# A change to a kernel

A Trainium2 kernel in raw Bass. Each change is traced through the code before it is run; then its result is given, and at the end why.

## The inputs

From the reference program:

~~~python
kernel_name = 'mk_gnn_resnorm_d4_gnn_r16_1fafc5'
~~~

The reference program's inputs, by name, type and shape:

~~~text
x: float32 [3125, 96]
src: int32 [53125]
dst: int32 [53125]
edge_attr_32: float32 [53125, 32]
L1_gnn_W1_msg: float32 [96, 96]
L1_gnn_W1_edge: float32 [32, 96]
L1_gnn_W1_root: float32 [96, 96]
L1_gnn_b1: float32 [96]
L1_gnn_W2_msg: float32 [96, 96]
L1_gnn_W2_edge: float32 [32, 96]
L1_gnn_W2_root: float32 [96, 96]
L1_gnn_b2: float32 [96]
L3_gnn_W1: float32 [96, 96]
L3_gnn_b1: float32 [96]
L3_gnn_gn_weight: float32 [96]
L3_gnn_gn_bias: float32 [96]
L3_gnn_gn_mean_scale: float32 [96]
L3_gnn_W2: float32 [96, 96]
L3_gnn_b2: float32 [96]
~~~

## The kernel

This version passes the check below. Parts that the changes do not touch are left out, as marked.

~~~python
import concourse.bass as bass
from concourse import mybir
from contextlib import ExitStack
F32 = mybir.dt.float32
F16 = mybir.dt.float16
BF16 = mybir.dt.bfloat16
I32 = mybir.dt.int32
ALU = mybir.AluOpType
ACT = mybir.ActivationFunctionType
X_AXIS = mybir.AxisListType.X
N, F, DE, E = 3125, 96, 32, 53125
P = 125
T = N // P
C = E // P
# ... lines 15 to 17 left out
K = 128
W = 25
S = P // W
NW = N // W
WK = -(-E // (NW * K))
WIN = WK * K
HOTW = T * W + 1
ATW = N + 3
BLK = 4
BANK = 512
G = 5
GE = G * P
HB = 5
EPS = 1e-5
class Chain:
    def __init__(self, eng, sem):
        self.eng, self.sem, self.n = eng, sem, 0
    def __call__(self, ins):
        self.n += 1
        ins.then_inc(self.sem, 1)
        self.eng.wait_ge(self.sem, self.n)
def build(nc, x, src, dst, src_cols, ea_t, w, out):
    top = ExitStack()
    with top:
        def keep(name, shape, dt):
            return top.enter_context(nc.sbuf_tensor(name, shape, dt))
        def sem(name):
            return top.enter_context(nc.semaphore(name))
        at = keep("counts", [P, T, ATW], F16)
        ident = keep("ident", [128, 128], F32)
        ident16 = keep("ident16", [P, 2, P], F16)
        dinv = keep("dinv", [P, T], F32)
        dinv_lo = keep("dinv_lo", [P, T], F32)
        dsqrt = keep("dsqrt", [P, T], F32)
        has_in = keep("has_in", [P, T], F32)
        end_idx = keep("end_idx", [P, T], I32)
        start_f = keep("start_f", [1, T], F32)
        ev_d = nc.dram_tensor("edge_values", (E + WIN, 3), F32).ap()
        mask_d = nc.dram_tensor("segment_mask", (1, E), BF16).ap()
        y_d = nc.dram_tensor("messages", (N, 2 * F), F16).ap()
        root_d = nc.dram_tensor("root_parked", (N, F), F32).ap()
        scan_d = nc.dram_tensor("running_max", (E, F), F32).ap()
        ctx = dict(nc=nc, sem=sem, at=at, ident=ident, ident16=ident16, dinv=dinv, dinv_lo=dinv_lo, dsqrt=dsqrt, has_in=has_in,
# ... lines 61 to 66 stand in the diff
        with ExitStack() as st:
            hs = hop_state(ctx, st, "l0")
            hops(ctx, "l0", hs, xs, 1.0, 0.0, 0, 2, norm=xs)
        node_product(ctx, "c1w", xs, "W1_msg", "W1_root", "b1")
        edge_conv(ctx, "c1", src_cols, ea_t, "W1_edge")
        with ExitStack() as st:
            c1 = st.enter_context(nc.sbuf_tensor("c1", [P, T, F], F32))
            conv_result(ctx, "c1r", c1, None)
            node_product(ctx, "c2w", c1, "W2_msg", "W2_root", "b2")
        edge_conv(ctx, "c2", src_cols, ea_t, "W2_edge")
        with ExitStack() as st:
            c2 = st.enter_context(nc.sbuf_tensor("c2", [P, T, F], F32))
            conv_result(ctx, "c2r", c2, xs)
        with ExitStack() as st:
            hs = hop_state(ctx, st, "l2")
            h = hs["uf"]
            hops(ctx, "l2", hs, xs, 0.9, 0.1, 7, 2, norm=xs)
            node_product(ctx, "g1w", xs, "g_W1", hs=hs)
            hops(ctx, "g1", hs, h, 1.0, 0.0, 0, 1, bias="g_b1")
            node_product(ctx, "g2w", h, "g_W2", hs=hs, graph_norm=True)
            hops(ctx, "g2", hs, h, 1.0, 0.0, 0, 1, bias="g_b2", norm=xs, out=out)
def bc(ap, n):
    return ap.unsqueeze(2).to_broadcast([ap.shape[0], ap.shape[1], n])
def node_view(dram):
    return dram.rearrange("(t p) f -> p t f", p=P)
def build_counts(c, src, dst, xs, x):
    nc = c["nc"]
    with ExitStack() as st:
        def sb(name, shape, dt):
            return st.enter_context(nc.sbuf_tensor(name, shape, dt))
        tab = dict(iota=sb("iota", [K, HOTW], F16), wbase=sb("wbase", [K, NW], F32), start_i=sb("start_i", [1, NW], I32))
        with ExitStack() as s1:
            edge_values(c, s1, src, dst, tab, xs, x)
        with ExitStack() as s1:
            table_rounds(c, s1, tab)
def edge_values(c, st, src, dst, tab, xs, x):
    nc, sem, ident = c["nc"], c["sem"], c["ident"]
    def sb(name, shape, dt):
        return st.enter_context(nc.sbuf_tensor(name, shape, dt))
    di, si, pv = sb("di", [P, C], I32), sb("si", [P, C], I32), sb("pv", [P, 1], I32)
    ev = sb("ev", [P, C, 3], F32)
    dstf, srcf, pvf = sb("dstf", [P, C], F32), sb("srcf", [P, C], F32), sb("pvf", [P, 1], F32)
    tile16, sub16 = sb("tile16", [P, C], F16), sb("sub16", [P, C], F16)
    tmp, neq = sb("tmp", [P, C], F32), sb("neq", [P, C], F32)
    mask = sb("mask", [P, C], BF16)
    pidx, fidx = sb("pidx", [K, 1], F32), sb("fidx", [K, K], F32)
# ... lines 113 to 119 left out
    before = sb("before", [P, S, NW], F32)
    hist = sb("hist", [P, S], F32)
    pad = sb("pad", [K, 3 * WK], F32)
    ps = st.enter_context(nc.psum_tensor("hist_ps", [128, BANK], F32))
    ps2 = st.enter_context(nc.psum_tensor("start_ps", [128, BANK], F32))
    s_dst, s_src, s_prev, s_iota, s_ch = (sem(f"k_{n}") for n in ("dst", "src", "prev", "iota", "chain"))
    s_ev, s_mask, s_hot, s_hist, s_part, s_start, s_store = (
        sem(f"k_{n}") for n in ("ev", "mask", "hot", "hist", "part", "start", "store"))
    dst_v, src_v = (a.rearrange("(p c) -> p c", p=P) for a in (dst, src))
    ev_flat = c["ev_d"].rearrange("e a -> (e a)")
    with nc.Block() as block:
        @block.sync
        def _(sp):
            sp.dma_start(di[:, :], dst_v).then_inc(s_dst, 16)
            sp.dma_start(si[:, :], src_v).then_inc(s_src, 16)
            sp.dma_start(xs[:, :, :], node_view(x)).then_inc(c["x_loaded"], 16)
            sp.wait_ge(s_ev, 1)
            sp.dma_start(ev_flat[0:3 * E].rearrange("(p c) -> p c", p=P), ev[:, :, :].rearrange("p c a -> p (c a)")).then_inc(s_store, 16)
            sp.dma_start(ev_flat[3 * E:3 * (E + WIN)].rearrange("(p c) -> p c", p=K), pad[:, :]).then_inc(s_store, 16)
            sp.wait_ge(s_mask, 1)
            sp.dma_start(c["mask_d"].rearrange("o (p c) -> (o p) c", p=P), mask[:, :]).then_inc(s_store, 16)
            sp.wait_ge(s_store, 48)
            sp.wait_ge(c["x_loaded"], 16)
        @block.scalar
        def _(act):
            act.wait_ge(s_iota, 1)
            with nc.allow_non_contiguous_dma(reason="the last dst of each partition, single values"):
                act.dma_start(pv[1:P, 0:1], dst_v[0:P - 1, C - 1:C]).then_inc(s_prev, 16)
            act.wait_ge(s_prev, 16)
        @block.gpsimd
        def _(pool):
            pool.memset(pv[:, :], -1).then_inc(s_iota, 1)
            pool.iota(i25[:, :], pattern=[[1, T]], base=0, channel_multiplier=0,
                      allow_small_or_imprecise_dtypes=True).then_inc(s_iota, 1)
            pool.iota(pidx[:, :], pattern=[[0, 1]], base=0, channel_multiplier=1,
                      allow_small_or_imprecise_dtypes=True).then_inc(s_iota, 1)
            pool.iota(fidx[:, :], pattern=[[1, K]], base=0, channel_multiplier=0,
                      allow_small_or_imprecise_dtypes=True).then_inc(s_iota, 1)
            pool.iota(tab["iota"][:, :], pattern=[[1, HOTW]], base=0, channel_multiplier=0,
                      allow_small_or_imprecise_dtypes=True).then_inc(s_iota, 1)
            pool.iota(tab["wbase"][:, :], pattern=[[W, NW]], base=0, channel_multiplier=0,
                      allow_small_or_imprecise_dtypes=True).then_inc(s_iota, 1)
        @block.vector
        def _(v):
# ... lines 164 to 168 left out
            v.wait_ge(s_iota, 4)
# ... lines 170 to 178 left out
            v.wait_ge(s_dst, 16)
            ch(v.tensor_copy(dstf[:, :], di[:, :]))
            tile_of(tmp[:, :], dstf[:, :], P)
            ch(v.tensor_copy(tile16[:, :], tmp[:, :]))
            v.tensor_tensor(hot_t[:, :, :], bc(tile16[:, :], T), i25[:, :].unsqueeze(1).to_broadcast([P, C, T]), ALU.is_equal)
            ch(v.scalar_tensor_tensor(tmp[:, :], tmp[:, :], -float(P), dstf[:, :], ALU.mult, ALU.add))
            tile_of(tmp[:, :], tmp[:, :], W)
            ch(v.tensor_copy(sub16[:, :], tmp[:, :]))
            v.tensor_tensor(hot_s[:, :, :], bc(sub16[:, :], S), i25[:, 0:S].unsqueeze(1).to_broadcast([P, C, S]),
                            ALU.is_equal).then_inc(s_hot, 1)
            v.wait_ge(s_src, 16)
            v.tensor_copy(ev[:, :, 2], dstf[:, :])
            ch(v.tensor_copy(srcf[:, :], si[:, :]))
            tile_of(tmp[:, :], srcf[:, :], P)
            v.scalar_tensor_tensor(ev[:, :, 1], tmp[:, :], -float(P), srcf[:, :], ALU.mult, ALU.add)
            v.scalar_tensor_tensor(ev[:, :, 0], tmp[:, :], float(W), dstf[:, :], ALU.mult, ALU.add).then_inc(s_ev, 1)
            v.wait_ge(s_hist, 1)
            ch(v.tensor_tensor(pair[:, :, :], ps[0:P, 0:G * S].rearrange("p (b s) -> p b s", s=S), same[:, :, :], ALU.mult))
            v.reduce_sum(hist[:, :], pair[:, :, :].rearrange("p b s -> p s b"), X_AXIS).then_inc(s_part, 1)
            v.wait_ge(s_start, 1)
            v.tensor_copy(tab["start_i"][:, :], ps2[0:1, 0:NW])
            v.tensor_copy(c["start_f"][:, :], ps2[0:1, 0:NW].rearrange("o (t s) -> o t s", s=S)[:, :, 0])
            v.wait_ge(s_prev, 16)
            ch(v.tensor_copy(pvf[:, :], pv[:, :]))
            v.tensor_tensor(neq[:, 1:C], dstf[:, 1:C], dstf[:, 0:C - 1], ALU.not_equal)
            ch(v.tensor_tensor(neq[:, 0:1], dstf[:, 0:1], pvf[:, :], ALU.not_equal))
            v.tensor_scalar(mask[:, :], neq[:, :], NEG, None, ALU.mult).then_inc(s_mask, 1)
        @block.tensor
        def _(pe):
            pe.wait_ge(s_hot, 1)
            for g in range(C // G):
                last = pe.matmul(ps[0:P, 0:G * S], hot_t[:, g * G:(g + 1) * G, :].rearrange("p c t -> p (c t)"),
                                 hot_s[:, g * G:(g + 1) * G, :].rearrange("p c s -> p (c s)"),
                                 start=(g == 0), stop=(g == C // G - 1))
            last.then_inc(s_hist, 1)
            pe.wait_ge(s_part, 1)
            for b in range(S):
                last = pe.matmul(ps2[0:1, 0:NW], hist[:, b:b + 1], before[:, b, :], start=(b == 0), stop=(b == S - 1))
            last.then_inc(s_start, 1)
def table_rounds(c, st, tab):
    nc, sem, at, iota, wbase, start_i = c["nc"], c["sem"], c["at"], tab["iota"], tab["wbase"], tab["start_i"]
    def sb(name, shape, dt):
        return st.enter_context(nc.sbuf_tensor(name, shape, dt))
# ... lines 222 to 240 stand in the diff
                for q in mine:
                    eng.wait_ge(s_win[q], 16 * t)
                    eng.sem_inc(s_gate, 1)
# ... lines 244 to 319 stand in the diff
                pool.iota(pidx[:, :], pattern=[[0, 1]], base=0, channel_multiplier=1,
                          allow_small_or_imprecise_dtypes=True).then_inc(s_iota, 1)
                pool.iota(fidx[:, :], pattern=[[1, P]], base=0, channel_multiplier=0,
# ... lines 323 to 335 stand in the diff
            def _(act):
                act.wait_ge(s_sq, 1)
                act.activation(root[:, :], loops[:, :], ACT.Sqrt).then_inc(s_root, 1)
# ... lines 339 to 351 stand in the diff
                flat = at[:, :, :].rearrange("p t d -> p (t d)")
                for k in range(T):
                    a = flat[:, k * (ATW + P):k * (ATW + P) + P]
                    v.tensor_tensor(a, a, ident[0:P, 0:P], ALU.add)
                v.wait_ge(s_root, 1)
                ch(v.reciprocal(y[:, :], root[:, :]))
                ch(v.tensor_tensor(e[:, :], y[:, :], y[:, :], ALU.mult))
                ch(v.tensor_tensor(e[:, :], e[:, :], loops[:, :], ALU.mult))
                ch(v.tensor_scalar(e[:, :], e[:, :], -0.5, 1.5, ALU.mult, ALU.add))
                ch(v.tensor_tensor(c["dinv"][:, :], y[:, :], e[:, :], ALU.mult))
                v.tensor_scalar(c["dinv_lo"][:, :], c["dinv"][:, :], LO, None, ALU.mult)
                v.tensor_copy(c["ident16"][:, 0, :], ident[0:P, 0:P])
                v.tensor_scalar(c["ident16"][:, 1, :], ident[0:P, 0:P], 1.0 / LO, None, ALU.mult)
                v.scalar_tensor_tensor(c["dsqrt"][:, :], loops[:, :], 1.0 / LO, c["dinv"][:, :], ALU.mult, ALU.mult)
                v.wait_ge(s_end, 1)
                ch(v.tensor_scalar(e[:, :], ps2[0:P, 0:T], 1.0, 0.0, ALU.subtract, ALU.max))
                v.tensor_copy(c["end_idx"][:, :], e[:, :])
def row_vector(c, name, n):
    return c["w"][name].rearrange("(o f) -> o f", o=1).to_broadcast([n, F])
def hop_state(c, st, tag):
    nc = c["nc"]
    def sb(name, shape, dt):
        return st.enter_context(nc.sbuf_tensor(f"{tag}_{name}", shape, dt))
    wide = sb("wide", [P, N], F32)
    return dict(u=[sb("u0", [P, T, 2 * F], F16), sb("u1", [P, T, 2 * F], F16)], uf=sb("uf", [P, T, F], F32),
                wide=wide, xa=wide[:, 0:T * F].rearrange("p (t f) -> p t f", f=F), clo=sb("clo", [P, HB, F], F32),
                cf=sb("cf", [P, T], F32), cl=sb("cl", [P, T], F32))
class RowNorm:
    def __init__(self, c, st, tag, xs, sq, n=G):
        self.c, self.xs, self.n = c, xs, n
        nc = c["nc"]
        self.sq = sq
        self.mean, self.var, self.y, self.e = (
            st.enter_context(nc.sbuf_tensor(f"{tag}_{k}", [P, n], F32)) for k in ("mean", "var", "y", "e"))
        self.s_mid, self.s_sq, self.s_var, self.s_root = (c["sem"](f"{tag}_{k}") for k in ("mid", "sq", "var", "root"))
        self.groups = 0
    def vector(self, v, ch, g, h):
        x = self.xs[:, g * self.n:(g + 1) * self.n, :]
        sq = self.sq
        mean, var, y, e = (a[:, :] for a in (self.mean, self.var, self.y, self.e))
        ch(v.tensor_tensor(x, x, h, ALU.add))
        ch(v.reduce_sum(mean, x, X_AXIS))
        ch(v.tensor_scalar(mean, mean, 1.0 / F, None, ALU.mult))
        v.tensor_tensor(x, x, bc(mean, F), ALU.subtract).then_inc(self.s_mid, 1)
        v.wait_ge(self.s_sq, g + 1)
        ch(v.reduce_sum(var, sq, X_AXIS))
        v.tensor_scalar(var, var, 1.0 / F, EPS, ALU.mult, ALU.add).then_inc(self.s_var, 1)
        v.wait_ge(self.s_root, g + 1)
# ... lines 400 to 402 left out
    def scalar(self, act, g):
        act.wait_ge(self.s_mid, g + 1)
        act.activation(self.sq, self.xs[:, g * self.n:(g + 1) * self.n, :], ACT.Square).then_inc(self.s_sq, 1)
        act.wait_ge(self.s_var, g + 1)
        act.activation(self.y[:, :], self.var[:, :], ACT.Sqrt).then_inc(self.s_root, 1)
# ... lines 408 to 412 left out
def hops(c, tag, h, x0, keep, teleport, pairs, tail, norm=None, bias=None, out=None):
    nc, sem, at = c["nc"], c["sem"], c["at"]
    u, uf, xa, clo, cf, cl = (h[n] for n in ("u", "uf", "xa", "clo", "cf", "cl"))
    NG = T // G
    with ExitStack() as st:
        ps = st.enter_context(nc.psum_tensor(f"{tag}_ps", [128, HB, BANK], F32))
        s_ch, s_pre, s_prehi, s_b = (sem(f"{tag}_{n}") for n in ("ch", "pre", "prehi", "b"))
        s_pe, s_clo, s_w, s_uf, s_hi, s_u = (sem(f"{tag}_{n}") for n in ("pe", "clo", "w", "uf", "hi", "u"))
        s_out, s_stored = sem(f"{tag}_out"), sem(f"{tag}_stored")
# ... lines 422 to 432 left out
        with nc.Block() as block:
            @block.gpsimd
            def _(pool):
                pool.sem_inc(s_w, HB)
            @block.sync
            def _(sp):
                if bias:
                    sp.dma_start(b_sb[:, :], row_vector(c, bias, P)).then_inc(s_b, 16)
                if out is not None:
                    for g in range(NG):
                        sp.wait_ge(s_out, g + 1)
                        sp.dma_start(node_view(out)[:, g * G:(g + 1) * G, :], norm[:, g * G:(g + 1) * G, :]).then_inc(s_stored, 16)
                    sp.wait_ge(s_stored, 16 * NG)
            @block.tensor
            def _(pe):
                def one(hop, t, n, last_hop):
                    pe.wait_ge(s_w, n)
                    for k in range(T):
                        if t == 0:
                            pe.wait_ge(s_u, n + k)
                        last = pe.matmul(ps[:, t % HB, 0:2 * F], at[:, k, t * P:t * P + 128], u[hop][:, k, :],
                                         start=(k == 0), stop=(k == T - 1))
                    last.then_inc(s_pe, 1)
                program(pe, one)
            @block.scalar
            def _(act):
                for g in range(NG):
                    gs = slice(g * G, (g + 1) * G)
                    act.wait_ge(s_pre, g + 1)
                    act.activation(u[0][:, gs, 0:F], uf[:, gs, :], ACT.Copy, scale=1.0 / LO).then_inc(s_prehi, 1)
                    act.activation(xa[:, gs, :], uf[:, gs, :], ACT.Copy, scale=teleport).then_inc(s_prehi, 1)
                def one(hop, t, n, last_hop):
                    b = t % HB
                    act.wait_ge(s_pe, n)
                    act.wait_ge(s_w, n)
                    act.activation(clo[:, b, :], ps[0:P, b, F:2 * F], ACT.Copy, scale=cl[:, t:t + 1]).then_inc(s_clo, 1)
                    if not last_hop:
                        act.wait_ge(s_uf, n)
                        act.activation(u[(hop + 1) % 2][:, t, 0:F], uf[:, t, :], ACT.Copy, scale=1.0 / LO).then_inc(s_hi, 1)
                    elif rn and t % G == G - 1:
                        rn.scalar(act, t // G)
                program(act, one)
            @block.vector
            def _(v):
# ... lines 477 to 480 left out
                for g in range(NG):
                    gs = slice(g * G, (g + 1) * G)
                    v.tensor_tensor(uf[:, gs, :], x0[:, gs, :], bc(c["dinv_lo"][:, gs], F), ALU.mult).then_inc(s_pre, 1)
                for g in range(NG):
                    gs = slice(g * G, (g + 1) * G)
                    v.wait_ge(s_prehi, 2 * g + 1)
                    v.scalar_tensor_tensor(u[0][:, gs, F:2 * F], u[0][:, gs, 0:F], -LO, uf[:, gs, :],
                                           ALU.mult, ALU.add).then_inc(s_u, G)
# ... lines 489 to 498 left out
                def one(hop, t, n, last_hop):
                    b = t % HB
                    v.wait_ge(s_clo, n)
                    v.scalar_tensor_tensor(uf[:, t, :], ps[0:P, b, 0:F], cf[:, t:t + 1], clo[:, b, :],
                                           ALU.mult, ALU.add).then_inc(s_w, 1)
                    v.wait_ge(s_w, n + HB)
                    v.tensor_tensor(uf[:, t, :], uf[:, t, :], xa[:, t, :], ALU.add).then_inc(s_uf, 1)
                    if not last_hop:
                        v.wait_ge(s_hi, n)
                        v.scalar_tensor_tensor(u[(hop + 1) % 2][:, t, F:2 * F], u[(hop + 1) % 2][:, t, 0:F], -LO,
                                               uf[:, t, :], ALU.mult, ALU.add).then_inc(s_u, 1)
# ... lines 510 to 513 left out
def node_product(c, tag, xs, w1, w2=None, bias=None, hs=None, graph_norm=False):
    nc, sem, ident = c["nc"], c["sem"], c["ident"]
# ... lines 516 to 520 left out
    with ExitStack() as st:
        def sb(name, shape, dt=F32):
            return st.enter_context(nc.sbuf_tensor(f"{tag}_{name}", shape, dt))
# ... lines 524 to 526 left out
        root = sb("root", [P, T, F]) if w2 else None
# ... lines 528 to 531 left out
        pt = st.enter_context(nc.psum_tensor(f"{tag}_pt", [128, 3, BANK], F32))
        py = st.enter_context(nc.psum_tensor(f"{tag}_py", [128, 4, BANK], F32))
        s_w, s_scaled, s_t, s_c, s_y, s_hi, s_o, s_st, s_ch, s_n, s_m = (
            sem(f"{tag}_{n}") for n in ("w", "scaled", "t", "c", "y", "hi", "o", "st", "ch", "n", "m"))
# ... lines 536 to 540 left out
        with nc.Block() as block:
            @block.sync
            def _(sp):
                sp.dma_start(wc[0:F, 0:F], c["w"][w1]).then_inc(s_w, 16)
                if graph_norm:
                    with nc.allow_non_contiguous_dma(reason="vectors of F values, one to a partition"):
                        for i, name in enumerate(("gn_weight", "gn_bias", "gn_scale")):
                            sp.dma_start(par[:, i:i + 1], c["w"][name].rearrange("(f o) -> f o", o=1)).then_inc(s_w, 16)
                if w2:
                    sp.dma_start(wc[0:F, F:m], c["w"][w2]).then_inc(s_w, 16)
                    sp.dma_start(wc[F:kk, F:m], c["w"][bias].rearrange("(o f) -> o f", o=1)).then_inc(s_w, 16)
                    yv, rv = node_view(c["y_d"]), node_view(c["root_d"])
                    cuts = [0, 8, 16, 24, T]
                    for a, b in zip(cuts, cuts[1:]):
                        sp.wait_ge(s_o, -(-b // per))
                        sp.dma_start(yv[:, a:b, :], y[:, a:b, :]).then_inc(s_st, 16)
                    sp.dma_start(rv, root[:, :, :]).then_inc(s_st, 16)
                    sp.wait_ge(s_st, 16 * len(cuts))
            @block.tensor
            def _(pe):
                def turn(i):
                    if i >= 3:
                        pe.wait_ge(s_c, i - 2)
                    for t in turns[i]:
                        last = pe.transpose(pt[0:F, i % 3, (t % BLK) * P:(t % BLK + 1) * P], xs[:, t, :], ident[0:P, 0:P])
                    last.then_inc(s_t, 1)
# ... lines 567 to 574 left out
                for b, r in enumerate(batches):
# ... lines 576 to 582 left out
                    for j, t in enumerate(r):
                        last = pe.matmul(py[0:P, b % 4, j * m:(j + 1) * m], xt[:, t * P:(t + 1) * P], wc[:, :],
                                         start=True, stop=True)
                    last.then_inc(s_y, 1)
            @block.scalar
            def _(act):
                def copy(i):
                    r = turns[i]
                    act.wait_ge(s_t, i + 1)
                    a = dict(accum_out=part[:, i:i + 1]) if graph_norm else {}
                    act.activation(xt[0:F, r.start * P:r.stop * P], pt[0:F, i % 3, 0:len(r) * P], ACT.Copy, **a).then_inc(s_c, 1)
# ... lines 594 to 608 left out
                if w2:
                    done = 0
                    for b, r in enumerate(batches):
# ... lines 612 to 615 left out
                        act.activation(y[:, r.start:r.stop, 0:F], of(r, slice(0, F)), ACT.Copy, scale=1.0 / LO).then_inc(s_hi, 1)
            @block.gpsimd
            def _(pool):
                if w2:
                    pool.memset(xt[F:kk, :], 1.0).then_inc(s_scaled, 1)
                    pool.memset(wc[F:kk, 0:F], 0.0).then_inc(s_scaled, 1)
            @block.vector
            def _(v):
                ch = Chain(v, s_ch)
                if w2:
                    v.wait_ge(s_w, n_w)
                    v.tensor_scalar(wc[0:F, 0:F], wc[0:F, 0:F], LO, None, ALU.mult).then_inc(s_scaled, 1)
                if graph_norm:
# ... lines 629 to 631 left out
                    v.scalar_tensor_tensor(col[:, 0:1], col[:, 1:2], -1.0 / N, par[:, 2:3], ALU.mult, ALU.mult).then_inc(s_m, 1)
# ... lines 633 to 636 left out
                    v.sem_inc(s_m, 1)
# ... lines 638 to 641 left out
                    v.scalar_tensor_tensor(col[:, 5:6], col[:, 0:1], col[:, 4:5], par[:, 1:2], ALU.mult, ALU.add).then_inc(s_m, 1)
                for b, r in enumerate(batches):
                    if w2:
# ... lines 645 to 647 left out
                        v.tensor_copy(root[:, r.start:r.stop, :], of(r, slice(F, m))).then_inc(s_o, 1)
                    else:
                        v.wait_ge(s_y, b + 1)
                        v.tensor_copy(y[:, r.start:r.stop, :], of(r, slice(0, F))).then_inc(s_o, 1)
def edge_conv(c, tag, src_cols, ea_t, w_edge):
    nc, ident, ident16 = c["nc"], c["ident"], c["ident16"]
    sems = []
    def sem(name):
        sems.append(nc.alloc_semaphore(name=name))
        return sems[-1]
    n_it = C // (G * G)
    slot = [q % 2 for q in range(G)]
    ago = [1, 3] + [2] * (G - 2)
    with ExitStack() as st:
        def sb(name, shape, dt):
            return st.enter_context(nc.sbuf_tensor(f"{tag}_{name}", shape, dt))
# ... lines 664 to 670 left out
        msg = st.enter_context(nc.psum_tensor(f"{tag}_msg", [128, 2, 2, BANK], F32))
        tr = st.enter_context(nc.psum_tensor(f"{tag}_tr", [128, 2, BANK], F32))
        s_w, s_init, s_idx, s_msg, s_scan, s_half, s_tr, s_back, s_gate = (
            sem(f"{tag}_{n}") for n in ("w", "init", "idx", "msg", "scan", "half", "tr", "back", "gate"))
        s_gat, s_ea, s_mk, s_st = ([sem(f"{tag}_{n}{q}") for q in range(G)] for n in ("gat", "ea", "mk", "st"))
        scan_v = c["scan_d"].rearrange("(g j p) f -> g p j f", j=G, p=P)
        with nc.Block() as block:
            @block.sync
            def _(sp):
                sp.dma_start(idx_all[:, 0:C], src_cols).then_inc(s_w, 16)
                sp.dma_start(we[F:128, :], c["w"][w_edge]).then_inc(s_w, 16)
                with sp.Fori(0, n_it) as i:
                    for q in range(G):
                        n = i * G + q
                        sp.wait_ge(s_msg, n + 1)
                        sp.sem_inc(s_gate, 1)
                        sp.dma_start(comb[F:128, q, :], ea_t[:, bass.ds(n * GE, GE)]).then_inc(s_ea[q], 16)
                        sp.wait_ge(s_scan, n + 1)
                        sp.sem_inc(s_gate, 1)
                        sp.dma_start(mk[:, q, :], c["mask_d"][:, bass.ds(n * GE, GE)].to_broadcast([F, GE])).then_inc(s_mk[q], 16)
            @block.gpsimd
            def _(pool):
                for s in (s_msg, s_scan, s_tr, s_back):
                    pool.sem_inc(s, G)
                for s in s_st:
                    pool.sem_inc(s, 16)
                with pool.Fori(0, n_it) as i:
                    for q in range(G):
                        n = i * G + q
                        pool.wait_ge(s_msg, n + 1)
                        pool.wait_ge(s_idx, n + 1)
                        pool.sem_inc(s_gate, 1)
                        for j in range(G):
                            pool.indirect_dma_start(
                                out=gat[:, q, j, :], out_offset=None, in_=c["y_d"],
                                in_offset=bass.IndirectOffsetOnAxis(ap=idx[:, q, j:j + 1], axis=0),
                            ).then_inc(s_gat[q], 16)
            @block.tensor
            def _(pe):
                def messages(i, q):
                    n = i * G + q
                    pe.wait_ge(s_scan, n + (G + 1 - ago[q]))
                    pe.wait_ge(s_ea[q], 16 * i + 16)
                    pe.wait_ge(s_gat[q], 16 * G * i + 16 * G)
                    for j in range(G):
                        b, o = divmod(j, BLK)
                        at = msg[0:F, slot[q], b, o * P:(o + 1) * P]
                        pe.matmul(at, gat[:, q, j, 0:F], ident16[:, 0, :], start=True, stop=False)
                        pe.matmul(at, gat[:, q, j, F:2 * F], ident16[:, 1, :], start=False, stop=False)
                        last = pe.matmul(at, we[F:128, :], comb[F:128, q, j * P:(j + 1) * P], start=False, stop=True)
                    last.then_inc(s_msg, 1)
                def turn_back(i, q):
# ... lines 723 to 725 left out
                    for j in range(G):
                        last = pe.transpose(tr[0:P, slot[q], j * F:(j + 1) * F], comb[0:F, q, j * P:(j + 1) * P],
# ... lines 728 to 758 left out
            def _(act):
                with act.Fori(0, n_it) as i:
                    for q in range(G):
                        n = i * G + q
                        act.wait_ge(s_st[q], 16 * i + 16)
                        act.wait_ge(s_tr, n + (G + 1))
                        act.copy(back[:, q, :], tr[0:P, slot[q], 0:G * F]).then_inc(s_back, 1)
                        act.wait_ge(s_back, n + (G + 1))
                        act.dma_start(scan_v[bass.ds(n, 1), :, :, :].rearrange("o p j f -> (o p) j f"),
                                      back[:, q, :].rearrange("p (j f) -> p j f", f=F)).then_inc(s_st[q], 16)
                for q in range(G):
                    act.wait_ge(s_st[q], 16 * n_it + 16)
    nc.clear_and_free_semaphores(sems)
    nc.all_engine_barrier()
def conv_result(c, tag, res, norm):
    nc, sem = c["nc"], c["sem"]
    with ExitStack() as st:
        root = st.enter_context(nc.sbuf_tensor(f"{tag}_root", [P, T, F], F32))
        s_g = [sem(f"{tag}_g{g}") for g in range(T // G)]
        s_r, s_ch = sem(f"{tag}_r"), sem(f"{tag}_ch")
        rn = None
        if norm is not None:
            sq = st.enter_context(nc.sbuf_tensor(f"{tag}_sq", [P, G, F], F32))
# ... lines 782 to 784 left out
            def _(pool):
                for t in range(T):
                    pool.indirect_dma_start(out=res[:, t, :], out_offset=None, in_=c["scan_d"],
                                            in_offset=bass.IndirectOffsetOnAxis(ap=c["end_idx"][:, t:t + 1], axis=0),
                                            ).then_inc(s_g[t // G], 16)
            @block.sync
            def _(sp):
                sp.dma_start(root[:, :, :], node_view(c["root_d"])).then_inc(s_r, 16)
            @block.scalar
            def _(act):
                if rn:
                    for g in range(T // G):
                        rn.scalar(act, g)
            @block.vector
            def _(v):
                ch = Chain(v, s_ch)
                v.wait_ge(s_r, 16)
                for g in range(T // G):
                    gs = slice(g * G, (g + 1) * G)
                    v.wait_ge(s_g[g], 16 * G)
                    ch(v.tensor_tensor(res[:, gs, :], res[:, gs, :], bc(c["has_in"][:, gs], F), ALU.mult))
                    ch(v.tensor_tensor(root[:, gs, :], root[:, gs, :], res[:, gs, :], ALU.add))
                    ch(v.scalar_tensor_tensor(res[:, gs, :], root[:, gs, :], 0.01, root[:, gs, :], ALU.mult, ALU.max))
                    if rn:
                        rn.vector(v, ch, g, res[:, gs, :])
# ... lines 810 to 834 left out
~~~

## The check

Each version is built for the chip and then run in the instruction-level simulator with its race detector on. The run must end, and the outputs must be finite and agree with the reference within bounds. A version can fail by a data race, a semaphore race, a deadlock, NaN or inf, wrong values, a read of memory that it has not written, or a refusal by the build. The simulator fills memory that was never written with NaN and refuses most reads of bytes that still belong to an earlier tile.

## Change 1, to the kernel above

~~~diff
--- before.py
+++ after.py
@@ -61,6 +61,7 @@
                    end_idx=end_idx, start_f=start_f, ev_d=ev_d, mask_d=mask_d, y_d=y_d,
                    root_d=root_d, scan_d=scan_d, w=w)
         xs = keep("x_state", [P, T, F], F32)
+        ctx["deg"] = keep("deg", [P, T], F32)
         ctx["x_loaded"] = x_loaded = sem("x_loaded")
         build_counts(ctx, src, dst, xs, x)
         degrees(ctx)
@@ -222,19 +223,42 @@
     hot = sb("hot", [K, S, WK, HOTW], F16)
     low = sb("low_hot", [K, S, WK, 128], F16)
     win = sb("win", [K, NW, WK, 3], F32)
-    key, lkey, far = (sb(n, [K, S, WK], F32) for n in ("key", "low_key", "far"))
-    ps = st.enter_context(nc.psum_tensor("count_ps", [128, 4, 2, BANK], F32))
-    s_gate, s_key, s_hot, s_bank, s_flush = (sem(f"t_{n}") for n in ("gate", "key", "hot", "bank", "flush"))
+    key, lkey = sb("key", [K, S, WK], F32), sb("low_key", [K, S, WK], F32)
+    key_n, far, out_by = (sb(n, [K, S, WK], F32) for n in ("key_next", "far", "out_by"))
+    ones = sb("deg_ones", [P, 2], F16)
+    ps = st.enter_context(nc.psum_tensor("count_ps", [128, 3, 2, BANK], F32))
+    ps_deg = st.enter_context(nc.psum_tensor("deg_ps", [128, BANK], F32))
+    s_gate, s_step, s_key, s_low, s_hot, s_bank, s_flush, s_one, s_deg = (
+        sem(f"t_{n}") for n in ("gate", "step", "key", "low", "hot", "bank", "flush", "one", "deg"))
     s_win = [sem(f"t_win{q}") for q in range(S)]
-    slot = [q % 4 for q in range(S)]
-    ago = [1] + [4] * (S - 1)
+    slot = [q % 3 for q in range(S)]
+    ago = [2, 2, 3, 3, 3]
     FIRST = BLK * P
+    STEPS = 5
+    def pieces(w_slot):
+        for b, (lo, hi) in enumerate(((0, FIRST // W), (FIRST // W, T))):
+            yield slice(lo, hi), ps[0:P, w_slot, b, 0:(hi - lo) * W].rearrange("p (h d) -> p h d", d=W)
+    def products(pe, w_slot, lows, hots):
+        for k in range(WK):
+            for b, (lo, hi) in enumerate(((0, FIRST), (FIRST, T * W))):
+                last = pe.matmul(ps[:, w_slot, b, 0:hi - lo], lows[:, k, :], hots[:, k, lo:hi],
+                                 start=(k == 0), stop=(k == WK - 1))
+        return last
+    def edges_from(first):
+        return c["ev_d"][bass.ds(first, WIN), :].rearrange("(p k) a -> p (k a)", p=K)
+    def key_steps(v, edges, base, k_out, l_out, tmp):
+        yield (lambda: v.tensor_tensor(k_out, edges[0], base, ALU.subtract),
+               lambda: v.tensor_tensor(tmp, edges[2], base, ALU.subtract))
+        yield (lambda: v.tensor_scalar(l_out, tmp, float(W - 1), None, ALU.subtract),)
+        yield (lambda: v.scalar_tensor_tensor(tmp, tmp, -1.0, l_out, ALU.mult, ALU.max),)
+        yield (lambda: v.tensor_scalar(tmp, tmp, 0.0, 1.0, ALU.max, ALU.min),)
+        yield (lambda: v.scalar_tensor_tensor(l_out, tmp, 128.0, edges[1], ALU.mult, ALU.add),)
     with nc.Block() as block:
         def load_windows(eng, mine):
             def load(q, n):
                 first = eng.value_load(start_i[0:1, bass.ds(n, 1)], min_val=0, max_val=E)
                 eng.dma_start(win[:, bass.ds(n, 1), :, :].rearrange("p o k a -> p (o k a)"),
-                              c["ev_d"][bass.ds(first, WIN), :].rearrange("(p k) a -> p (k a)", p=K)).then_inc(s_win[q], 16)
+                              edges_from(first)).then_inc(s_win[q], 16)
             for q in mine:
                 load(q, q)
             with eng.Fori(1, T) as t:
@@ -244,76 +268,99 @@
                     load(q, t * S + q)
         @block.sync
         def _(sp):
-            load_windows(sp, range(0, S, 2))
+            load_windows(sp, range(0, S))
+        @block.gpsimd
+        def _(pool):
+            pool.memset(ones[:, :], 1.0).then_inc(s_one, 1)
+            pool.sem_inc(s_bank, S)
+            pool.sem_inc(s_flush, S)
+            with pool.Fori(0, T) as t:
+                for q in range(S):
+                    pool.wait_ge(s_bank, S * t + q + 1)
+                    pool.wait_ge(s_key, t + 1)
+                    pool.tensor_tensor(low[:, q, :, :], iota[:, 0:128].unsqueeze(1).to_broadcast([K, WK, 128]),
+                                       bc(lkey[:, q, :], 128), ALU.subtract).then_inc(s_low, 1)
         @block.vector
         def _(v):
             v.memset(at[:, :, N:ATW], 0.0)
-            with v.Fori(0, T) as t:
-                for q in range(S):
-                    v.wait_ge(s_win[q], 16 * t + 16)
-                def mine(a):
-                    return win[:, bass.ds(t * S, S), :, a]
-                base = bc(wbase[:, bass.ds(t * S, S)], WK)
-                v.wait_ge(s_hot, t * S + 1)
-                v.tensor_tensor(key[:, :, :], mine(0), base, ALU.subtract)
-                v.tensor_tensor(far[:, :, :], mine(2), base, ALU.subtract).then_inc(s_key, 1)
-                v.wait_ge(s_key, 5 * t + 1)
-                v.tensor_scalar(lkey[:, :, :], far[:, :, :], float(W - 1), None, ALU.subtract).then_inc(s_key, 1)
-                v.wait_ge(s_key, 5 * t + 2)
-                v.scalar_tensor_tensor(far[:, :, :], far[:, :, :], -1.0, lkey[:, :, :], ALU.mult, ALU.max).then_inc(s_key, 1)
-                v.wait_ge(s_key, 5 * t + 3)
-                v.tensor_scalar(far[:, :, :], far[:, :, :], 0.0, 128.0, ALU.max, ALU.mult).then_inc(s_key, 1)
-                v.wait_ge(s_key, 5 * t + 4)
-                v.tensor_tensor(lkey[:, :, :], far[:, :, :], mine(1), ALU.add).then_inc(s_key, 1)
-                v.wait_ge(s_key, 5 * t + 5)
+            def steps_of(t):
+                edges = [win[:, bass.ds(t * S, S), :, a] for a in range(3)]
+                return key_steps(v, edges, bc(wbase[:, bass.ds(t * S, S)], WK), key_n[:, :, :], out_by[:, :, :], far[:, :, :])
+            def step(now, n):
+                for make in now:
+                    last = make()
+                last.then_inc(s_step, 1)
+                return n
+            def tile(t, more):
+                v.wait_ge(s_step, STEPS * t + STEPS)
+                v.wait_ge(s_low, S * t + 1)
+                v.wait_ge(s_hot, S * t + 1)
+                v.tensor_copy(lkey[:, :, :], out_by[:, :, :])
+                v.tensor_copy(key[:, :, :], key_n[:, :, :]).then_inc(s_key, 1)
+                v.wait_ge(s_key, t + 1)
+                nxt = steps_of(t + 1) if more else None
                 for q in range(S):
                     v.wait_ge(s_bank, S * t + q + 1)
                     for k in range(WK):
-                        v.tensor_scalar(low[:, q, k, :], iota[:, 0:128], lkey[:, q, k:k + 1], None, ALU.is_equal)
                         last = v.tensor_scalar(hot[:, q, k, :], iota[:, :], key[:, q, k:k + 1], None, ALU.is_equal)
-                    last.then_inc(s_hot, 1)
+                    v.wait_ge(s_low, S * t + q + 2)
+                    v.tensor_scalar(low[:, q, :, :], low[:, q, :, :], 0.0, None, ALU.is_equal).then_inc(s_hot, 1)
+                    if more:
+                        if q == 0:
+                            for r in range(S):
+                                v.wait_ge(s_win[r], 16 * t + 32)
+                        v.wait_ge(s_step, STEPS * (t + 1) + q)
+                        step(next(nxt), None)
+            v.sem_inc(s_low, 1)
+            v.sem_inc(s_hot, 1)
+            for r in range(S):
+                v.wait_ge(s_win[r], 16)
+            for i, now in enumerate(steps_of(0)):
+                if i:
+                    v.wait_ge(s_step, i)
+                step(now, None)
+            with v.Fori(0, T - 1) as t:
+                tile(t, True)
+            tile(T - 1, False)
+            v.wait_ge(s_deg, T)
+            v.tensor_copy(c["deg"][:, :], ps_deg[0:P, 0:T])
         @block.tensor
         def _(pe):
+            def degrees_of(t):
+                for k in range(T):
+                    last = pe.matmul(ps_deg[0:P, bass.ds(t, 1)], at[:, k, bass.ds(t * P, P)], ones[:, 0:1],
+                                     start=(k == 0), stop=(k == T - 1))
+                last.then_inc(s_deg, 1)
+            pe.wait_ge(s_one, 1)
             with pe.Fori(0, T) as t:
                 for q in range(S):
                     n = t * S + q
                     pe.wait_ge(s_flush, n + (S + 1 - ago[q]))
                     pe.wait_ge(s_hot, n + 2)
-                    for k in range(WK):
-                        for b, (lo, hi) in enumerate(((0, FIRST), (FIRST, T * W))):
-                            last = pe.matmul(ps[:, slot[q], b, 0:hi - lo], low[:, q, k, :], hot[:, q, k, lo:hi],
-                                             start=(k == 0), stop=(k == WK - 1))
-                    last.then_inc(s_bank, 1)
+                    products(pe, slot[q], low[:, q, :, :], hot[:, q, :, :]).then_inc(s_bank, 1)
+            pe.wait_ge(s_flush, NW + S)
+            for t in range(T):
+                degrees_of(t)
         @block.scalar
         def _(act):
             with act.Fori(0, T) as t:
                 for q in range(S):
                     n = t * S + q
                     act.wait_ge(s_bank, n + (S + 1))
-                    where = bass.ds(n * W, W)
-                    act.copy(at[:, 0:FIRST // W, where],
-                             ps[0:P, slot[q], 0, 0:FIRST].rearrange("p (h d) -> p h d", d=W))
-                    act.copy(at[:, FIRST // W:T, where],
-                             ps[0:P, slot[q], 1, 0:T * W - FIRST].rearrange("p (h d) -> p h d", d=W)).then_inc(s_flush, 1)
-        @block.gpsimd
-        def _(pool):
-            pool.sem_inc(s_hot, 1)
-            pool.sem_inc(s_bank, S)
-            pool.sem_inc(s_flush, S)
-            load_windows(pool, range(1, S, 2))
+                    for i, (tiles, counts) in enumerate(pieces(slot[q])):
+                        last = act.copy(at[:, tiles, bass.ds(n * W, W)], counts)
+                    last.then_inc(s_flush, 1)
 def degrees(c):
     nc, sem, at, ident = c["nc"], c["sem"], c["at"], c["ident"]
     with ExitStack() as st:
         def sb(name, shape, dt):
             return st.enter_context(nc.sbuf_tensor(name, shape, dt))
-        ones = sb("deg_ones", [P, 2], F16)
+        deg = c["deg"]
         tri, pidx, fidx = sb("tri", [P, P], F32), sb("d_pidx", [P, 1], F32), sb("d_fidx", [P, P], F32)
         one_row = sb("one_row", [1, P], F32)
-        deg, loops, y, e, root = (sb(f"d_{n}", [P, T], F32) for n in ("deg", "loops", "y", "e", "root"))
-        ps = st.enter_context(nc.psum_tensor("deg_ps", [128, BANK], F32))
+        loops, y, e, root = (sb(f"d_{n}", [P, T], F32) for n in ("loops", "y", "e", "root"))
         ps2 = st.enter_context(nc.psum_tensor("end_ps", [128, BANK], F32))
-        s_one, s_deg, s_ch, s_end, s_iota, s_root = (sem(f"d_{n}") for n in ("one", "deg", "chain", "end", "iota", "root"))
-        s_degc, s_sq = sem("d_degc"), sem("d_sq")
+        s_tri, s_sq, s_ch, s_end, s_iota, s_root = (sem(f"d_{n}") for n in ("tri", "sq", "chain", "end", "iota", "root"))
         with nc.Block() as block:
             @block.gpsimd
             def _(pool):
@@ -323,13 +370,7 @@
                           allow_small_or_imprecise_dtypes=True).then_inc(s_iota, 1)
             @block.tensor
             def _(pe):
-                pe.wait_ge(s_one, 1)
-                for t in range(T):
-                    for k in range(T):
-                        last = pe.matmul(ps[:, t:t + 1], at[:, k, t * P:t * P + 128], ones[:, 0:1],
-                                         start=(k == 0), stop=(k == T - 1))
-                last.then_inc(s_deg, 1)
-                pe.wait_ge(s_degc, 1)
+                pe.wait_ge(s_tri, 1)
                 pe.matmul(ps2[0:P, 0:T], tri[:, :], deg[:, :], start=True, stop=False)
                 pe.matmul(ps2[0:P, 0:T], one_row[:, :], c["start_f"][:, :], start=False, stop=True).then_inc(s_end, 1)
             @block.scalar
@@ -339,13 +380,9 @@
             @block.vector
             def _(v):
                 ch = Chain(v, s_ch)
-                v.memset(ones[:, :], 1.0).then_inc(s_one, 1)
                 v.memset(one_row[:, :], 1.0)
                 v.wait_ge(s_iota, 2)
-                v.tensor_scalar(tri[:, :], fidx[:, :], pidx[:, :], None, ALU.is_ge)
-                v.wait_ge(s_deg, 1)
-                ch(v.tensor_copy(deg[:, :], ps[0:P, 0:T]))
-                v.sem_inc(s_degc, 1)
+                v.tensor_scalar(tri[:, :], fidx[:, :], pidx[:, :], None, ALU.is_ge).then_inc(s_tri, 1)
                 v.tensor_scalar(c["has_in"][:, :], deg[:, :], 1.0, None, ALU.min)
                 v.tensor_scalar(loops[:, :], deg[:, :], 1.0, None, ALU.add).then_inc(s_sq, 1)
                 v.wait_ge(s_sq, 1)
~~~

### Trace

1. Hunks in order.
   - Hunk 1: a kept buffer `deg` [P, T] F32, held in `ctx["deg"]`.
   - Hunk 2: `table_rounds` gains `key_next`, `out_by` and `deg_ones`. `count_ps` goes from 4 to 3 slots, and `deg_ps` is added. Semaphores `step`, `low`, `one` and `deg` are new, `slot` and `ago` change, and `key_steps` is added.
   - Hunk 3: all window loads go to SP. Pool writes `low` as a difference, and Vector prepares the next tile's keys and turns `low` into a one-hot. PE adds the degree products, and the flush is rewritten through `pieces`.
   - Hunks 4 and 5: `degrees` loses its degree matmuls, `ones`, `s_one`, `s_deg` and `s_degc`. PE now waits `s_tri`.

2. Constants: T=25, S=5, W=25, NW=125. WK=ceil(53125/16000)=4, so WIN=512. HOTW=626 and FIRST=500. PSUM: `count_ps` has 3*2=6 banks and `deg_ps` has one, 7 of 8. `edge_values` closes its stack before this one opens, so the banks fit.

3. PSUM slots. `slot`=[0,1,2,0,1]. Over n=0..9 the slots are 0,1,2,0,1,0,1,2,0,1. Does each wait cover the last user?
   - q=0 at n=5 uses slot 0, last used at n=3, two ago. The wait is `s_flush` >= 5+6-2=9, which is 5 initial plus flushes 0..3.
   - q=1 at n=6: last user n=4, needs 10, and the wait is 10.
   - q=3 and q=4: last user three ago, `ago` 3.
   - q=2 at n=7: last user n=2, and `ago` 3 is stricter than needed.
   - First trips: n=0 waits 4 and n=1 waits 5, both met by Pool's 5. n=3 waits 6, which is flush 0.

   No cycle, because every wait names an earlier n.

4. Initial increments. Pool adds 5 to `s_bank`, then 5 to `s_flush`. PE's first increment of `s_bank` needs `s_flush` >= 4, so it follows both. Vector adds 1 to `s_low` and 1 to `s_hot`. Could Pool's `s_low` increment come first and meet Vector's wait of 1? Pool needs `s_key` >= 1, and that increment stands behind Vector's wait `s_low` >= 1. It could not.

5. Loads. Each q waits `s_win[q]` >= 16*t before load t, so one DMA per semaphore is in flight. Vector waits 16 for tile 0 and 16t+32 before the steps of tile t+1. At t=23 that is 400, the final value. `win` has its own place per n, so no slot is reused.

6. Key steps. Tile 0 makes five steps, `s_step`=5. In `tile(t)` the q-th step waits 5(t+1)+q, so each step sees its predecessor. The loop calls `next(nxt)` five times, matching the five yields. `tile(24)` waits 125: 5 plus 24*5=125.
   Does step 0 overwrite `key_next` before its copy is done? The copies precede `s_key`, and Vector waits `s_key` >= t+1. The Trainium skill calls the Vector queue strict FIFO with a flush between operations, so the marked second copy covers the first. Closed.

7. `lkey` and `key`. Pool reads `lkey` in tile t. Vector overwrites it after `s_low` >= S*t+1, which is the initial 1 plus all Pool writes of earlier tiles. `key` is overwritten after `s_hot` >= S*t+1, all earlier tiles. Pool's first read waits `s_key` >= t+1. Both directions are ordered.

8. `low` and `hot`. For n=7 (t=1, q=2), Pool and Vector both wait `s_bank` >= 8: 5 plus products 0..2, so the product that used `low[2]` and `hot[2]` is complete. Vector then waits `s_low` >= 9: the initial 1 plus Pool outputs 0..7, including this one. The in-place compare follows and signals `s_hot`; PE waits n+2=9. Last trip n=124: `s_low` 126, `s_hot` 126, both reached.

9. Values. For a destination offset d in 0..24, max(-d, d-24) <= 0 clamps to 0. Offsets 25 and -1 give 1. `lkey` is then the local source, or at least 128 for an outside real edge. `iota - lkey` lies between -252 and 127, integers exact in F16, and only equality yields 0. Could padding rows do harm? Their fill is in left-out lines. A fill of -1 gives `lkey` 127, which reaches PSUM row 127 at most; that is outside 0:P, and its negative `key` matches no `iota`. A fill of 3125 gives 3253, no match. A fill beyond the F16 range would give an infinite difference that the compare turns into 0; the printed lines do not settle that value.

10. Operands. Pool's `tensor_tensor` has three SBUF operands of shape [128, 4, 128] and no PSUM. Pool's single `memset` of `ones` feeds PE through `s_one`. All of `low` and all 626 columns of `hot` are written before PE reads.

11. Flush. `pieces` gives tiles 0:20 from columns 0:500 and 20:25 from 0:125 of the second bank, as before. The final copy carries the increment on ScalarE's strict FIFO.

12. Degrees on PE. It waits `s_flush` >= 130: 5 plus 125 flushes, so all counts are in `at`. Group t reads columns t*125..t*125+124, ending at 3124, hence never the memset padding. Each group ends before the next start. Does that start spoil an earlier column? The Trainium skill's PSUM page says `first_mm` clears bits, not data, and earlier columns take no more additions. 25 increments meet `s_deg` >= 25 before Vector reads the bank.

13. `degrees`. `c["deg"]` is written in the previous block and read here. `one_row` precedes `tri` on Vector, and `s_tri` orders both before PE. The removed `s_degc` and `s_deg` guarded a copy that is gone. The removed `s_deg` also kept the PE reads of `at` ahead of the identity additions; those reads now finish in the earlier block, before Vector's `s_deg` wait. `s_sq` still orders `loops` for ScalarE. No removed name remains in the printed lines.

14. Space. Table phase: `at` 156400, `hot` 25040, `xs` 9600, `win` 6000, `low` 5120, tables 2252, and about 2700 of the rest come to near 207100 of about 212800 bytes. Hop phase: kept 156400+512+500+500+100+9600+100=167712; hop state 19200+9600+12500+1920+200=43420; total 211132. That leaves about 1700 bytes for left-out buffers. The kept growth is 100 bytes, and a bias row plus row statistics take about 464, so it appears to fit.

15. Weighing. The riskiest new access is the Pool write of `low[q]`, shared among Pool, Vector and PE. It is closed by `pool.wait_ge(s_bank, S * t + q + 1)` and `v.wait_ge(s_low, S * t + q + 2)`. Residual doubts are the unseen fill and the tight hop space. The forecast is that the version passes.

Verdict before the run: it passes the check (chance of passing: 84 in 100).

### Result

The version passed the check.

## Why change 1 passed

A near version produced NaN or inf:

~~~text
NonfiniteError: low_hot has 12672 nonfinite elements, 19.3359375%
~~~

From that version to this one:

~~~diff
--- before.py
+++ after.py
@@ -252,6 +252,6 @@
         yield (lambda: v.tensor_scalar(l_out, tmp, float(W - 1), None, ALU.subtract),)
         yield (lambda: v.scalar_tensor_tensor(tmp, tmp, -1.0, l_out, ALU.mult, ALU.max),)
-        yield (lambda: v.tensor_scalar(tmp, tmp, 0.0, 128.0, ALU.max, ALU.mult),)
-        yield (lambda: v.tensor_tensor(l_out, tmp, edges[1], ALU.add),)
+        yield (lambda: v.tensor_scalar(tmp, tmp, 0.0, 1.0, ALU.max, ALU.min),)
+        yield (lambda: v.scalar_tensor_tensor(l_out, tmp, 128.0, edges[1], ALU.mult, ALU.add),)
     with nc.Block() as block:
         def load_windows(eng, mine):
~~~

The riskiest point is the new F16 intermediate. Pool writes `iota - lkey` into `low`, and Vector turns it into 0 or 1 afterwards. The passing kernel compared against an F32 `lkey` and stored only 0 or 1, so `ALU.max, ALU.mult` with 128 could grow freely there.

The near version kept that unbounded product. A record 513 or more outside the window, with a source of 0 or more, gives an `lkey` of at least 65664, so all 128 of its differences are at least 65537 in size, beyond F16's largest finite value of 65504 (a format fact, not from a skill page).

The message fits whole records: 12672 = 99 × 128, and 12672 / 0.193359375 = 65536 = 128 × 4 × 128, one `q` slice of `low_hot`. So 99 of 512 records overflowed. Real edges near a window are unlikely to be 512 nodes away. The records are likely the `pad` rows in a window running past E, whose fill is left out.

`v.tensor_scalar(tmp, tmp, 0.0, 1.0, ALU.max, ALU.min)` caps the excess at 1. The next step adds only 128 to the source, so a real edge's difference stays within -252 to 127. The deciding rule comes from the message: a nonfinite element in `low_hot` fails the run, even where the later compare might yield 0. Whether a chip would give right values with infinities is not run.

The trace in hindsight. The forecast was right. Step 9 decided it: the clamp to 1 and the range -252 to 127.

Its words "an infinite difference that the compare turns into 0" are false as a way to close the doubt: the checker stops at the nonfinite `low_hot` itself. The step also rested on the left-out fill and did not tie the cap to far records; the pass settles that the capped values stay finite.

Step 14, "about 2700 of the rest", is false: the printed buffers give 512 + 500 + 700 + 400 + 4 = 2116, so about 206528 rather than 207100, before any padding. Its hop-phase remainder relied on left-out buffers. The pass settles that space suffices.

To carry over. When a change stores a difference in F16 where the earlier code stored only a comparison's 0 or 1, bound that difference for every record, padding included, because the simulator rejects a nonfinite intermediate.
